# A change to a kernel

A Trainium2 kernel in raw Bass. Each change is traced through the code before it is run; then its result is given, and at the end why.

## The inputs

From the reference program:

~~~python
kernel_name = 'mk_conv_attn_hybrid_d4_conv_nchw512_r2_e3ce12'
~~~

The reference program's inputs, by name, type and shape:

~~~text
x: float32 [4, 256, 32, 32]
L0_conv_g_w: float32 [1, 256]
L0_conv_g_b: float32 [1]
L0_conv_theta_w: float32 [1, 256]
L0_conv_theta_b: float32 [1]
L0_conv_phi_w: float32 [1, 256]
L0_conv_phi_b: float32 [1]
L0_conv_w_w: float32 [256, 1]
L0_conv_w_b: float32 [256]
L0_conv_bn_gamma: float32 [256]
L0_conv_bn_beta: float32 [256]
L0_conv_bn_mean: float32 [256]
L0_conv_bn_var: float32 [256]
L0_conv_fc1_w: float32 [32, 256]
L0_conv_fc2_w: float32 [256, 32]
L1_conv_Wq: float32 [256, 256]
L1_conv_Wkv: float32 [512, 256]
L1_conv_Wo: float32 [256, 256]
L1_conv_bo: float32 [256]
L2_attn_ip_w: float32 [256, 256]
L2_attn_ip_b: float32 [256]
L2_attn_fw_ln_g: float32 [2, 256]
L2_attn_fw_ln_b: float32 [2, 256]
L2_attn_fw_slow_w: float32 [2, 776, 256]
L2_attn_fw_out_w: float32 [2, 256, 256]
L2_attn_ff_ln_g: float32 [256]
L2_attn_ff_ln_b: float32 [256]
L2_attn_ff_w1: float32 [1024, 256]
L2_attn_ff_b1: float32 [1024]
L2_attn_ff_w2: float32 [256, 1024]
L2_attn_ff_b2: float32 [256]
L2_ffn_input_patterns: float32 [1024, 256]
L2_ffn_process_input_weights: float32 [512, 1024]
L2_ffn_process_values: float32 [512, 128]
L2_ffn_output_input_weights: float32 [1024, 128]
L2_ffn_output_patterns: float32 [1024, 256]
L3_attn_w_qkv: float32 [256, 768]
L3_attn_conv_w: float32 [8, 8]
L3_attn_conv_b: float32 [8]
L3_attn_bn_gamma: float32 [8]
L3_attn_bn_beta: float32 [8]
L3_attn_w_out: float32 [256, 256]
L3_attn_b_out: float32 [256]
L3_ffn_w1: float32 [8, 256, 512]
L3_ffn_b1: float32 [8, 512]
L3_ffn_w2: float32 [8, 512, 256]
L3_ffn_b2: float32 [8, 256]
L3_ffn_wg: float32 [256, 8]
L3_ffn_bg: float32 [8]
~~~

## The kernel

This version passes the check below. Parts that the changes do not touch are left out, as marked.

~~~python
from contextlib import ExitStack
import concourse.bass as bass
from concourse import mybir
ALU = mybir.AluOpType
ACT = mybir.ActivationFunctionType
AX = mybir.AxisListType
F32 = mybir.dt.float32
P = 128
B, C, HW = 4, 256, 1024
T = B * HW
CH = C // P
GROUP = 512
NG = T // GROUP
TILE = 128
NT = T // TILE
HEADS, DH = 8, 32
# ... lines 17 to 22 left out
class Steps:
    def __init__(self, eng, sem):
        self.eng, self.sem, self.n = eng, sem, 0
    def clear(self):
        self.eng.sem_clear(self.sem)
# ... lines 28 to 31 left out
    def sync(self):
        self.eng.wait_ge(self.sem, self.n)
    def done(self, ins):
        ins.then_inc(self.sem, 1)
        self.n += 1
        self.eng.wait_ge(self.sem, self.n)
# ... lines 38 to 42 left out
class Core:
# ... lines 44 to 52 left out
    def sb(self, name, shape, ctx=None):
        return (ctx or self.ctx).enter_context(self.nc.sbuf_tensor(name, shape, F32))
# ... lines 55 to 58 left out
    def credit(eng, sem, n):
        eng.sem_inc(sem, n)
# ... lines 61 to 85 left out
def conv_stage(k):
# ... lines 87 to 89 left out
    with ExitStack() as ctx:
        sb = lambda n, s: k.sb(n, s, ctx)
# ... lines 92 to 98 left out
        TH = sb("c_TH", [P, HW])
# ... lines 100 to 119 left out
        s_w, s_map, s_th, s_pool, s_fc1, s_hid, s_fc2, s_exp, s_gst, s_gavg, s_gvar, s_gsd, s_pg, s_img = (
            k.sem("s_c_" + n) for n in "w map th pool fc1 hid fc2 exp gst gavg gvar gsd pg img".split())
# ... lines 122 to 124 left out
        with nc.Block() as block:
# ... lines 126 to 134 left out
            def _(pe):
# ... lines 136 to 158 left out
                pe.wait_ge(s_img, B + 1)
# ... lines 160 to 171 left out
            def _(act):
# ... lines 173 to 175 left out
                with act.Fori(0, B) as b:
                    act.wait_ge(s_map, b + 1)
                    for n in range(2):
                        act.activation(G[:, 512 * n:512 * n + 512], bank[3 * n + 2][:, :], ACT.Identity,
                                       bias=rep_b[:, 2:3])
                        last = act.activation(TH[:, 512 * n:512 * n + 512], bank[3 * n][:, :], ACT.Identity,
                                              bias=rep_b[:, 0:1])
                    last.then_inc(s_th, 1)
# ... lines 184 to 196 left out
            def _(dve):
# ... lines 198 to 263 left out
                for b in range(B):
                    for h in range(CH):
                        xs = X[:, h, b * HW:(b + 1) * HW].rearrange("p (r w) -> p r w", r=32)
                        o = om[:, h, b, :].rearrange("p (r w) -> p r w", r=W).unsqueeze(3).broadcast_to([P, W, W, 2])
                        for r in range(2):
                            v = xs[:, 2 + r:30:2, 2:30].rearrange("p r (w c) -> p r w c", c=2)
                            last = dve.tensor_tensor(v, v, o, ALU.add)
                last.then_inc(s_dch, 1)
                dve.wait_ge(s_dch, own.n + 1)
@stage
def norm_stage(k, name, src, dst, gain=None, shift=None):
    nc = k.nc
    SET = NG // 2
    with ExitStack() as ctx:
        sq = k.sb(f"{name}_sq", [P, SET, CH, GROUP], ctx)
# ... lines 279 to 281 left out
        s_eps, s_mean, s_cen, s_sq, s_msq, s_std, s_rstd, s_bc, s_out, s_shift = (
            k.sem(f"s_{name}_{n}") for n in "eps mean cen sq msq std rstd bc out shift".split())
# ... lines 284 to 288 left out
        with nc.Block() as block:
# ... lines 290 to 293 left out
            def _(pe):
# ... lines 295 to 301 left out
                def squares(b):
                    pe.wait_ge(s_sq, SET * b + SET)
                    for h in range(CH):
                        for j in range(SET):
                            mm = pe.matmul(bank[2 + b][quarter(j), :], k.const("ones")[:, 0:32], sq[:, j, h, :],
                                           start=(h == 0), stop=(h == CH - 1))
                    mm.then_inc(s_msq, 1)
# ... lines 309 to 325 left out
            def _(act):
                k.load_table(act, ACT.Sqrt)
                act.wait_ge(s_eps, 1)
                def square(g):
                    act.wait_ge(s_cen, g + 1)
                    act.activation(sq[:, g % SET, :, :], at(dst, g), ACT.Square).then_inc(s_sq, 1)
# ... lines 332 to 349 left out
            def _(dve):
# ... lines 351 to 353 left out
                def invert(b):
                    dve.wait_ge(s_std, b + 1)
                    dve.reciprocal(rstd[:, b, :], std[:, b, :]).then_inc(s_rstd, 1)
                def scale(g):
# ... lines 358 to 361 left out
                    else:
                        for h in range(CH):
                            to = at(dst, g)[:, h, :]
                            last = dve.scalar_tensor_tensor(to, to, k.vec(gain, h), wide(g), ALU.mult, ALU.mult)
                        last.then_inc(s_out, 1)
# ... lines 367 to 382 left out
        s_w, s_mm, s_out = (k.sem(f"s_{name}_{n}") for n in "w mm out".split())
# ... lines 384 to 426 left out
        s_w, s_up, s_relu, s_down, s_out = (k.sem(f"s_ff_{n}") for n in "w up relu down out".split())
# ... lines 428 to 475 left out
def fast_weight_stage(k, layer, H):
# ... lines 477 to 479 left out
    LEN = TILE // B
    with ExitStack() as ctx:
        sb = lambda n, s: k.sb(f"{n_}_{n}", s, ctx)
# ... lines 483 to 485 left out
        dif = sb("dif", [P, QKN]); ex = sb("ex", [P, QKN])
# ... lines 487 to 496 left out
        away = nc.dram_tensor(f"{n_}_away", (NT, P, 3, C), F32).ap()
# ... lines 498 to 503 left out
        (s_w, s_staged, s_pj0, s_pj1, s_dif, s_exp, s_qk, s_tr, s_trc, s_ga, s_gb, s_bg, s_l8, s_qm, s_lo,
         s_t, s_l2, s_tt, s_z, s_nt, s_y, s_r0, s_ap, s_rk, s_pu, s_pt, s_ptc,
         s_o, s_ra, s_u, s_ui, s_m, s_fin, s_hold, s_okk, s_oq, s_om, s_late, s_zero, s_in, s_zx, s_go, s_dch) = (k.sem(f"s_{n_}_{n}") for n in names)
        bank, psum = k.bank, k.psum
        rows = lambda c: slice(32 * c, 32 * c + 32)
        flat = lambda ap: ap.rearrange("p h j -> p (h j)")
        pair = lambda c: slice(32 * (c % 2), 32 * (c % 2) + 32)
# ... lines 511 to 519 stand in the diff
            if start:
                start()
            for i in range(NT, NT + 3):
                body(i, False, i < NT + 1, i < NT + 2, True)
        def since(i, n):
            return not isinstance(i, int) or i >= n
        with nc.Block() as block:
            @block.sync
            def _(sp):
                sp.dma_start(w[:, :, :], d[f"slow{layer}"]).then_inc(s_w, 16)
                there = lambda i, n: away[bass.ds(i, 1), :, n, :].rearrange("o p c -> p (o c)")
                def body(i, new, inv, sol, rec):
                    v, s = i - 1, i - 2
                    if inv:
                        sp.wait_ge(s_qm, v + 1)
                        sp.dma_start(there(v, 2), qm[:, :, :].rearrange("p h j -> p (h j)")).then_inc(s_om, 16)
                    if new:
                        sp.wait_ge(s_qk, i + 1)
                        sp.dma_start(there(i, 0), kk[:, :]).then_inc(s_okk, 16)
                        sp.wait_ge(s_trc, i + 1)
                        sp.dma_start(there(i, 1), tr[:, 1, :, :].rearrange("p g t -> p (g t)")).then_inc(s_oq, 16)
                    if sol:
                        if since(i, 3):
                            sp.wait_ge(s_ui, s * 2)
                        sp.wait_ge(s_om, s * 16 + 16)
                        sp.wait_ge(s_okk, s * 16 + 16)
                        sp.wait_ge(s_oq, s * 16 + 16)
                        sp.dma_start(late[:, :, :], away[bass.ds(s, 1), :, :, :].rearrange("o p n c -> p (o n) c")
                                     ).then_inc(s_late, 16)
                bodies(body, sp)
            @block.gpsimd
            def _(pool):
                off = k.const("off")[:, 0:DH].unsqueeze(1).broadcast_to([P, HEADS, DH])
                def fetch(i):
                    pool.tensor_copy(stage[:, :, :].rearrange("p h (b n) -> p h b n", b=B), tokens(i)).then_inc(s_staged, 1)
                def body(i, new, inv, sol, rec):
                    if inv:
                        pool.wait_ge(s_bg, i)
                        if since(i, 2):
                            pool.wait_ge(s_t, i * 5 - 5)
                        pool.tensor_tensor(loff[:, :, :], bg[:, :, :], off, ALU.mult).then_inc(s_lo, 1)
                    if new:
                        pool.wait_ge(s_pj1, i + 1)
                        fetch(i + 1)
                fetch(0)
# ... lines 565 to 573 stand in the diff
            @block.tensor
            def _(pe):
                def project(i, n, lo, hi, sig):
# ... lines 577 to 626 left out
                def through_state(half):
                    for g in range(2):
                        for c in range(B):
# ... lines 630 to 645 left out
                def body(i, new, inv, sol, rec):
# ... lines 647 to 650 left out
                    if sol:
                        pe.wait_ge(s_zx, s + 1)
                        pe.wait_ge(s_hold, s + 1)
                        if since(i, 3):
                            pe.wait_ge(s_ptc, s)
                        pe.sem_inc(s_go, 1)
                        solve(z3x, given, s_y)
# ... lines 658 to 665 stand in the diff
                        pe.wait_ge(s_staged, i + 1)
                        if since(i, 1):
                            pe.wait_ge(s_dif, i)
                        project(i, 0, 0, QKN, s_pj0)
                    if inv:
                        pe.wait_ge(s_l8, v + 1)
                        if since(i, 2):
                            pe.wait_ge(s_nt, v)
                        pe.sem_inc(s_go, 1)
                        product(l8, l8t)
                    if sol:
                        pe.wait_ge(s_nt, s + 1)
                        pe.wait_ge(s_r0, s + 1)
                        pe.sem_inc(s_go, 1)
                        solve(ntx, first, s_ap)
                    if rec:
                        pe.wait_ge(s_ra, r * 2 + 1)
                        pe.sem_inc(s_go, 1)
                        through_state(1)
                    if new:
                        if since(i, 1):
                            pe.wait_ge(s_qk, i)
                        project(i, 1, QKN, 3 * C + HEADS, s_pj1)
                    if inv:
                        pe.wait_ge(s_l2, v + 1)
                        pe.sem_inc(s_go, 1)
                        product(z1, l2)
                    if sol:
                        pe.wait_ge(s_rk, s * 2 + 1)
                        pe.sem_inc(s_go, 1)
                        solve(ntx, later, s_ap)
                    if rec:
                        pe.wait_ge(s_u, r + 1)
                        pe.wait_ge(s_late, r * 16 + 16)
                        pe.sem_inc(s_go, 1)
                        read_state()
                    if inv:
                        pe.wait_ge(s_z, v * 2 + 1)
                        pe.sem_inc(s_go, 1)
                        product(z2, l2)
                    if rec:
# ... lines 707 to 709 left out
                        pe.sem_inc(s_go, 1)
                        new_state(0)
                    if inv:
                        pe.wait_ge(s_tt, v + 1)
                        pe.sem_inc(s_go, 1)
                        product(tt, l2)
                    if rec:
                        pe.wait_ge(s_ui, r * 2 + 1)
                        pe.sem_inc(s_go, 1)
# ... lines 719 to 724 left out
                    if sol:
                        pe.wait_ge(s_rk, s * 2 + 2)
                        pe.sem_inc(s_go, 1)
                        solve(ntx, later, s_ap)
                    if inv:
                        pe.wait_ge(s_z, v * 2 + 2)
                        pe.wait_ge(s_lo, v + 1)
                        pe.sem_inc(s_go, 1)
                        product(z3, loff)
                    if new:
                        pe.wait_ge(s_trc, i + 1)
                        pe.sem_inc(s_go, 1)
# ... lines 737 to 740 left out
                    if new:
                        pe.wait_ge(s_ga, i + 1)
                        pe.sem_inc(s_go, 1)
# ... lines 744 to 747 left out
            def _(act):
                def spread(to, of, scale, sig, at=rows):
                    for c in range(4):
                        last = act.activation(to[rows(c), :, at(c)], of[rows(c), :, :], ACT.Copy, scale=scale)
                    last.then_inc(sig, 1)
                def body(i, new, inv, sol, rec):
# ... lines 754 to 764 left out
                    if new:
                        act.wait_ge(s_dif, i + 1)
                        act.activation(ex[:, :], dif[:, :], ACT.Exp)
# ... lines 768 to 775 left out
                    if new:
                        act.wait_ge(s_tr, i + 1)
                        if since(i, 1):
# ... lines 779 to 783 left out
                    if inv:
                        act.wait_ge(s_z, v * 2 + 2)
                        if since(i, 2):
                            act.wait_ge(s_y, v)
                        spread(z3x, z3, 1.0, s_zx, pair)
                    if rec:
                        act.wait_ge(s_m, r + 2)
                        act.activation(tokens(r), bank[6][:, 256:512].rearrange("p (g b t) -> p g b t", g=2, b=B),
                                       ACT.Copy).then_inc(s_fin, 1)
                    if sol:
                        act.wait_ge(s_pt, s + 1)
                        if since(i, 3):
                            act.wait_ge(s_ra, s * 2)
                        act.activation(pkt[:, :], bank[2][:, 0:C], ACT.Copy).then_inc(s_ptc, 1)
                    if inv:
                        act.wait_ge(s_t, v * 5 + 5)
                        if since(i, 2):
# ... lines 801 to 809 stand in the diff
                groups = lambda ap: ap.rearrange("p (g e) -> p g e", e=DH)
                wide = lambda ap, n: ap.unsqueeze(2).broadcast_to([P, n, DH])
# ... lines 812 to 819 left out
                def sums(i):
                    dve.wait_ge(s_exp, i + 1)
                    own.mark(dve.tensor_reduce(sm[:, :], groups(ex[:, :]), AX.X, ALU.add))
                    own.done(dve.tensor_scalar(eb[:, 1, :], eb[:, 0, :], 1.0, None, ALU.add))
                    own.mark(dve.reciprocal(rs[:, :], sm[:, :]))
                    own.done(dve.reciprocal(eb[:, 2, :], eb[:, 1, :]))
                def softmax(i):
                    if since(i, 1):
# ... lines 828 to 830 left out
                    own.mark(dve.tensor_tensor(groups(q[:, :]), groups(ex[:, 0:C]), wide(rs[:, 0:HEADS], HEADS), ALU.mult))
                    own.mark(dve.tensor_tensor(groups(kk[:, :]), groups(ex[:, C:QKN]), wide(rs[:, HEADS:16], HEADS),
# ... lines 833 to 837 left out
                def lower(i):
                    dve.wait_ge(s_gb, i + 1)
                    if since(i, 1):
# ... lines 841 to 848 left out
                    dve.sem_inc(s_bg, 1)
                    own.mark(dve.tensor_tensor(l8[:, :, :], bg[:, :, :], small(1, HEADS), ALU.mult))
                    own.done(dve.tensor_tensor(z1[:, :, :], small(2, HEADS), l8t[:, :, :], ALU.subtract))
                    dve.sem_inc(s_l8, 1)
                def causal(i):
# ... lines 854 to 858 left out
                    dve.sem_inc(s_qm, 1)
# ... lines 860 to 872 left out
                def solved(s):
# ... lines 874 to 883 left out
                    dve.sem_inc(s_pu, 1)
# ... lines 885 to 887 left out
                def body(i, new, inv, sol, rec):
                    v, s, r = i - 1, i - 2, i - 3
                    if inv:
                        lower(v)
                        causal(v)
                    if new:
                        less_max(i)
                    if sol:
                        solution(s, 0)
                    if rec:
                        corrected(r)
                    if new:
                        sums(i)
                    if inv:
                        factor(v, 2, z2, z1)
                    if new:
                        softmax(i)
                    if sol:
                        solution(s, 1)
                    if inv:
                        if since(i, 2):
                            dve.wait_ge(s_y, v)
                        factor(v, 4, z3, z2)
                    if rec:
                        state(r)
                    if sol:
                        solved(s)
# ... lines 915 to 940 left out
def pattern_stage(k, H, unsure):
    nc, d = k.nc, k.d
    FAR = 2.0 ** 100
    N_IN, N_PROC, N_OUT, D_PV = 1024, 512, 1024, 128
    LAYERS = ((N_IN, 128, 2), (N_PROC, 64, 2), (N_OUT, 128, 3))
# ... lines 946 to 954 left out
    with ExitStack() as ctx:
        sb = lambda n, s: k.sb(f"pt_{n}", s, ctx)
# ... lines 957 to 1004 left out
        with nc.Block() as block:
# ... lines 1006 to 1054 left out
            def _(pe):
                def scores(s, u):
                    n = tile(s + 1, u)
                    b = 4 * u
                    if n_act(s - 1, u):
                        pe.wait_ge(s_g, n_act(s - 1, u))
                    for c in range(2):
                        for h in range(CH):
                            mm = pe.matmul(bank[b + c], H[:, h, TILE * n:TILE * n + TILE],
                                           w_in[:, h, 512 * c:512 * c + 512], start=(h == 0), stop=(h == CH - 1))
                    mm.then_inc(s_a, 1)
                def turn(s, u, b, chunks):
                    j = s - 3
                    pe.wait_ge(s_k, n_kept(j, u))
# ... lines 1069 to 1136 left out
            def _(act):
# ... lines 1138 to 1168 left out
                def weights(s):
                    j = s - 2
                    if not real(j) or layer(j) != PROC:
                        return
                    for u in range(2):
                        act.wait_ge(s_top, n_top(j, u))
                        act.activation(ex[:, u, :], acts[:, lane(j), u, 0:N_PROC], ACT.Exp,
                                       bias=top[:, u:u + 1]).then_inc(s_ex, 1)
# ... lines 1177 to 1223 left out
            def _(dve):
# ... lines 1225 to 1232 left out
                def close(j):
                    n, keep, counts = LAYERS[layer(j)]
# ... lines 1235 to 1266 left out
                    if layer(j) != PROC:
                        sure()
                        for u in range(2):
                            dve.scalar_tensor_tensor(a(u), a(u), kth[:, u, 0:1], a(u), ALU.is_ge,
                                                     ALU.mult).then_inc(s_k, 1)
                        return
                    sure()
                    for u in range(2):
                        dve.wait_ge(s_ex, n_top(j, u))
# ... lines 1276 to 1279 left out
                    for u in range(2):
                        dve.tensor_scalar(a(u), side[:, u, 0:n], tot[:, u, 1:2], None, ALU.mult).then_inc(s_k, 1)
# ... lines 1282 to 1287 left out
                dve.wait_ge(s_yc, NT // 2)
# ... lines 1289 to 1306 left out
def search_stage(k, H):
    nc, d = k.nc, k.d
    TAKEN = -(2.0 ** 100)
    N_IN, N_PROC, N_OUT, D_PV = 1024, 512, 1024, 128
    K_IN, K_PROC, K_OUT = 128, 64, 128
    with ExitStack() as ctx:
        sb = lambda n, s: k.sb(f"ps_{n}", s, ctx)
# ... lines 1314 to 1322 left out
        ex = sb("ex", [P, N_PROC]); tot = sb("tot", [P, 2])
        agg = sb("agg", [P, TILE])
        (s_w, s_staged, s_a, s_g, s_k, s_t, s_tc, s_p, s_gp, s_top, s_ex, s_kp, s_tp, s_tpc, s_ag, s_agc,
         s_o, s_go, s_ko, s_to, s_toc, s_y, s_x, s_dch) = (k.sem(f"s_ps_{n}") for n in (
             "w staged a g k t tc p gp top ex kp tp tpc ag agc o go ko to toc y x dch").split())
        bank, psum = k.bank, k.psum
        with nc.Block() as block:
# ... lines 1330 to 1340 left out
            def _(pe):
                pe.wait_ge(s_w, 80)
                k.credit(pe, s_a, 1)
                with pe.Fori(0, NT) as i:
                    pe.wait_ge(s_staged, i + 1)
                    pe.wait_ge(s_go, i + 1)
# ... lines 1347 to 1351 left out
                    pe.wait_ge(s_k, i + 1)
# ... lines 1353 to 1386 left out
            def _(act):
                flat = lambda ap: ap.rearrange("p b n -> p (b n)")
                k.credit(act, s_go, 1)
                with act.Fori(0, NT) as i:
# ... lines 1391 to 1397 left out
                    act.activation(ex[:, :], acts[:, 0:N_PROC], ACT.Exp, bias=top[:, 0:1]).then_inc(s_ex, 1)
# ... lines 1399 to 1403 left out
                    act.activation(acts[:, :], flat(psum[:, 0:2, :]), ACT.Gelu).then_inc(s_go, 1)
# ... lines 1405 to 1407 left out
            def _(dve):
# ... lines 1409 to 1417 left out
                with dve.Fori(0, NT) as i:
# ... lines 1419 to 1421 left out
                    dve.scalar_tensor_tensor(kept[:, :], left[:, :], TAKEN, acts[:, :], ALU.is_equal,
                                             ALU.mult).then_inc(s_k, 1)
# ... lines 1424 to 1426 left out
                    dve.wait_ge(s_ex, i + 1)
                    own.done(dve.scalar_tensor_tensor(kept[:, 0:N_PROC], left[:, 0:N_PROC], TAKEN, ex[:, :],
                                                      ALU.is_equal, ALU.mult, accum_out=tot[:, 0:1]))
                    own.done(dve.reciprocal(tot[:, 1:2], tot[:, 0:1]))
                    dve.tensor_scalar(kept[:, 0:N_PROC], kept[:, 0:N_PROC], tot[:, 1:2], None,
                                      ALU.mult).then_inc(s_kp, 1)
                    dve.wait_ge(s_go, i + 2)
# ... lines 1434 to 1439 left out
                dve.wait_ge(s_x, NT)
@stage
def head_mixing_stage(k, H):
    nc, d = k.nc, k.d
    QT_, QB = 16, 128
    NQ = QB // QT_
    NB = HW // QB
    MT = HW // P
    NPAIR = HEADS // 2
    TI = NB * NQ
    SCALE = float(DH) ** -0.5
    with ExitStack() as ctx:
        sb = lambda n, s: k.sb(f"hm_{n}", s, ctx)
# ... lines 1453 to 1457 left out
        HQ, PITCH = QT_ // 2, HW + 4
        kron = sb("kron", [P, HEADS, HQ])
# ... lines 1460 to 1466 stand in the diff
        A = sb("A", [P, MT, HEADS, QB])
        junk = sb("junk", [P, HW])
        ssq = sb("ssq", [P, B * TI]); ssum = sb("ssum", [P, 1])
        cbcol = sb("cbcol", [P, 1])
        lane = sb("lane", [P, CH, P])
        sums = sb("sums", [P, 1])
# ... lines 1473 to 1484 stand in the diff
            def _(sp):
                sp.dma_start(wq[:, :, :, :], d["hm_wq"]).then_inc(s_w, 16)
                sp.dma_start(w[:, :, :], d["hm_w"]).then_inc(s_w, 16)
                sp.dma_start(wcol[:, :], d["hm_wcol"]).then_inc(s_w, 16)
                sp.dma_start(wrow[:, :, :], d["hm_wrow"]).then_inc(s_w, 16)
# ... lines 1490 to 1501 stand in the diff
                    pool.wait_ge(s_s, b * TI + i + 1)
                    src = q[:, :, bass.ds(i * QT_, QT_)].unsqueeze(2).broadcast_to([P, NPAIR, 2, QT_])
                    pool.tensor_tensor(qd[:, u, :, :, :], src,
                                       qmask[:, :, :].unsqueeze(1).broadcast_to([P, NPAIR, 2, QT_]),
                                       ALU.mult).then_inc(s_qd, 1)
                def weights(b, i, u):
                    pool.wait_ge(s_rinv, b * TI + i + 1)
                    pool.tensor_tensor(mix[:, u, :], kron[:, :, :].rearrange("p g n -> p (g n)"),
                                       rinv[:, u:u + 1].broadcast_to([P, HEADS * HQ]), ALU.mult).then_inc(s_mix, 1)
                pool.wait_ge(s_w, 112)
                pool.wait_ge(s_kron, 1)
                k.credit(pool, s_s, 2)
                with pool.Fori(0, B) as b:
                    pool.wait_ge(s_v, b + 1)
                    pool.tensor_copy(hb[:, :, :], H[:, :, bass.ds(b * HW, HW)]).then_inc(s_hb, 1)
                    pool.wait_ge(s_q_act, b * 4 + 4)
                    pool.wait_ge(s_q_dve, b * 4 + 4)
# ... lines 1519 to 1531 stand in the diff
                pe.wait_ge(s_w, 112)
                k.credit(pe, s_v, 1)
                k.credit(pe, s_pv_ev, 2)
                k.credit(pe, s_cp, 1)
                with pe.Fori(0, B) as b:
                    def project():
                        pe.wait_ge(s_hb, b + 1)
                        pe.wait_ge(s_pv_ev, b * NB * 2 + 2)
                        for pr in range(NPAIR):
                            for n in range(2):
                                for h in range(CH):
                                    mm = pe.matmul(bank[2 * pr + n], wq[:, h, pr, :], hb[:, h, 512 * n:512 * n + 512],
                                                   start=(h == 0), stop=(h == CH - 1))
                                mm.then_inc(s_q, 1)
                        for pr in range(NPAIR):
                            if pr % 2 == 0:
                                pe.wait_ge(s_q_dve, b * 4 + pr // 2 + 1)
                            else:
                                pe.wait_ge(s_q_act, b * 4 + pr // 2 + 1)
                            for n in range(2):
                                for h in range(CH):
                                    mm = pe.matmul(bank[pr][64 * n:64 * n + 64, :], w[:, h, 64 * pr:64 * pr + 64],
                                                   hb[:, h, 512 * n:512 * n + 512], start=(h == 0), stop=(h == CH - 1))
                            mm.then_inc(s_k, 1)
                        pe.wait_ge(s_q_act, b * 4 + 4)
                        pe.wait_ge(s_q_dve, b * 4 + 4)
                        for m in range(MT):
                            if m == MT - 1:
                                pe.wait_ge(s_k_ev, b * 4 + 4)
                                pe.wait_ge(s_qd, b * TI + 2)
                            for h in range(CH):
                                mm = pe.matmul(bank[4 + m // 2][:, C * (m % 2):C * (m % 2) + C],
                                               hb[:, h, P * m:P * m + P], w[:, h, C:2 * C],
                                               start=(h == 0), stop=(h == CH - 1))
                        mm.then_inc(s_v, 1)
                    def value_sums():
                        pe.wait_ge(s_v_ev, b * 2 + 2)
# ... lines 1569 to 1572 left out
                        mm.then_inc(s_vs, 1)
                        pe.wait_ge(s_vs_ev, b + 1)
                    def scores(i, u):
                        for pr in range(NPAIR):
                            for c in range(2):
                                mm = pe.matmul(bank[2 * u + c][32 * pr:32 * pr + 32, :],
# ... lines 1579 to 1588 stand in the diff
                        for c in range(2):
# ... lines 1590 to 1596 stand in the diff
                        if free:
                            pe.wait_ge(s_ac, b * TI + i)
                        for m in range(MT):
# ... lines 1600 to 1602 left out
                    def values(n):
                        pe.wait_ge(s_ac, b * TI + n * NQ + NQ)
# ... lines 1605 to 1608 left out
                                    mm = pe.matmul(bank[6 + o][32 * j:32 * j + 32, 0:QB], v[:, m, DH * g:DH * g + DH],
                                                   A[:, 2 * (m % 4) + m // 4, g, :], start=(m == 0), stop=(m == MT - 1))
                        mm.then_inc(s_pv, 1)
# ... lines 1612 to 1619 stand in the diff
                                values(n - 1)
# ... lines 1621 to 1627 stand in the diff
                                turn(i - 1, 0, free=not first)
                    project()
                    scores(0, 0)
                    scores(1, 1)
                    value_sums()
                    pe.wait_ge(s_qd, b * TI + 3)
# ... lines 1634 to 1639 stand in the diff
                    block_of_queries(NB - 1, False, True)
                    turn(TI - 1, 1)
                    values(NB - 1)
                pe.wait_ge(s_run, B * TI + 1)
# ... lines 1644 to 1647 left out
                mm.then_inc(s_tot, 1)
            @block.scalar
# ... lines 1650 to 1657 stand in the diff
                        act.wait_ge(s_cp, b * TI + i + 2)
                        act.activation(junk[:, :], Aq[:, u, :], ACT.Square,
                                       accum_out=ssq[:, bass.ds(b * TI + i, 1)]).then_inc(s_sq, 1)
                    def keep(i, u, fresh=False):
                        act.wait_ge(s_aq, b * TI + i + 1)
                        if not fresh:
                            act.wait_ge(s_t, b * TI + i - 1)
                            act.wait_ge(s_run, b * TI + i)
                            act.wait_ge(s_sq, b * TI + i - 1)
                        act.activation(Aq[:, u, :], flat2(psum[:, 4:6, :]), ACT.Copy).then_inc(s_cp, 1)
                    for pr in range(NPAIR):
                        act.wait_ge(s_q, b * 8 + 2 * pr + 2)
                        act.activation(q[:, pr, 512:HW], bank[2 * pr + 1], ACT.Copy, scale=SCALE).then_inc(s_q_act, 1)
                    for pr in range(NPAIR):
                        act.wait_ge(s_k, b * 4 + pr + 1)
# ... lines 1673 to 1693 stand in the diff
            def _(dve):
                own = Steps(dve, s_pch)
                dve.wait_ge(s_w, 112)
                dve.tensor_tensor(kron[:, :, :], k.const("mkron")[:, 0:HEADS * HQ].rearrange("p (g n) -> p g n", g=HEADS),
                                  wcol[:, :].unsqueeze(2).broadcast_to([P, HEADS, HQ]), ALU.mult).then_inc(s_kron, 1)
                dve.memset(sums[:, :], 0.0).then_inc(s_run, 1)
                dve.wait_ge(s_run, 1)
                with dve.Fori(0, B) as b:
                    def maxima(i, u):
# ... lines 1703 to 1711 stand in the diff
                        dve.tensor_scalar(plus[:, :], Aq[:, u, :], cbcol[:, :], sums[:, :],
                                          ALU.add, ALU.add, accum_out=sums[:, :]).then_inc(s_run, 1)
                    def evacuate(i, t):
                        dve.wait_ge(s_t, b * TI + i + 1)
                        dve.tensor_copy(A[:, :, :, QT_ * t:QT_ * t + QT_].rearrange("p m g (r n) -> p r (m g) n", r=2),
                                        psum[:, 6:8, :].rearrange("p r (a n) -> p r a n", n=HQ)).then_inc(s_ac, 1)
                    def outputs(n):
                        dve.wait_ge(s_pv, b * NB + n + 1)
                        for o in range(CH):
                            dve.tensor_copy(H[:, o, bass.ds(b * HW + n * QB, QB)].rearrange("p (t n r) -> p t r n", n=HQ, r=2),
                                            bank[6 + o][:, 0:QB].rearrange("p (t r n) -> p t r n", r=2, n=HQ)).then_inc(s_pv_ev, 1)
# ... lines 1723 to 1734 stand in the diff
                                evacuate(i - 1, (t - 1) % NQ)
                    for pr in range(NPAIR):
                        dve.wait_ge(s_q, b * 8 + 2 * pr + 1)
                        dve.tensor_scalar(q[:, pr, 0:512], bank[2 * pr], SCALE, None, ALU.mult).then_inc(s_q_dve, 1)
                    dve.wait_ge(s_v, b + 2)
                    for m in range(2):
                        dve.tensor_copy(v[:, 4 * m:4 * m + 4, :],
                                        psum[:, 4 + 2 * m:6 + 2 * m, :].rearrange("p b (m c) -> p (b m) c", c=C)
                                        ).then_inc(s_v_ev, 1)
                    maxima(0, 0)
                    maxima(1, 1)
# ... lines 1746 to 1752 stand in the diff
                    block_of_queries(NB - 1, False, True)
                    running(TI - 1, 1)
                    evacuate(TI - 1, NQ - 1)
                    outputs(NB - 1)
                dve.wait_ge(s_sq, B * TI)
# ... lines 1758 to 1761 left out
                own.done(dve.tensor_scalar(st[:, 0, :], st[:, 0, :], 1.0 / (float(B) * HW * HW), None, ALU.mult))
                own.done(dve.tensor_scalar(st[:, 1, :], st[:, 1, :], 1.0 / HW, None, ALU.mult))
                cb = k.V[:, VEC["conv_b"], :]
                own.done(dve.tensor_scalar(st[:, 6, :], bank[1][:, 0:CH], 1.0 / (float(B) * HW * HW), None, ALU.mult))
# ... lines 1766 to 1771 left out
                own.done(dve.reciprocal(st[:, 5, :], st[:, 4, :]))
# ... lines 1773 to 1777 left out
                for h in range(CH):
                    for b in range(B):
                        to = H[:, h, HW * b:HW * b + HW]
# ... lines 1781 to 1783 left out
def expert_stage(k, H):
# ... lines 1785 to 1794 left out
    with ExitStack() as ctx:
        sb = lambda n, s: k.sb(f"ex_{n}", s, ctx)
# ... lines 1797 to 1800 left out
        before = sb("before", [P, P])
# ... lines 1802 to 1810 left out
        at = ctx.enter_context(nc.sbuf_tensor("ex_at", [P, 2, NT], U32))
# ... lines 1812 to 1830 left out
        with nc.Block() as block:
            @block.sync
            def _(sp):
# ... lines 1834 to 1845 left out
                def keep(hh, s, r):
                    sp.wait_ge(s_y, s + (2 + hh * NS))
                    sp.dma_start(rows_out[hh][bass.ds(s * P, P), :], ys[:, r, :]).then_inc(s_st[r], 16)
# ... lines 1849 to 1891 left out
            def _(pe):
# ... lines 1893 to 1965 left out
                pe.wait_ge(s_ttc, NT)
# ... lines 1967 to 1978 left out
            def _(act):
# ... lines 1980 to 1987 left out
                with act.Fori(0, S // 2) as j:
                    for u in range(2):
# ... lines 1990 to 1992 left out
                        for f in range(FT):
                            last = act.activation(ht[:, u, f, :], bank[4 + u][:, P * f:P * f + P], ACT.Relu,
                                                  bias=b1[:, bass.ds(e, 1), f])
                        last.then_inc(s_relu, 1)
            @block.vector
            def _(dve):
# ... lines 1999 to 2001 left out
                def route(hh):
# ... lines 2003 to 2064 left out
                    dve.sem_inc(s_place, 1)
# ... lines 2066 to 2123 left out
                dve.wait_ge(s_out, NT + 1)
# ... lines 2125 to 2138 left out
def store_stage(k, out, src=None):
# ... lines 2140 to 2142 left out
    with nc.Block() as block:
        @block.sync
        def _(sp):
            for h in range(CH):
                sp.dma_start(out[:, P * h:P * h + P, :].rearrange("b p n -> p b n"),
                             src[:, h, :].rearrange("p (b n) -> p b n", b=B)).then_inc(s, 16)
# ... lines 2149 to 2216 left out
    for row, (n, keep, slope) in enumerate(((1024, 128, 2.884), (512, 64, 2.884), (1024, 128, 3.3))):
# ... lines 2218 to 2261 left out
~~~

## The check

Each version is built for the chip and then run in the instruction-level simulator with its race detector on. The run must end, and the outputs must be finite and agree with the reference within bounds. A version can fail by a data race, a semaphore race, a deadlock, NaN or inf, wrong values, a read of memory that it has not written, or a refusal by the build. The simulator fills memory that was never written with NaN and refuses most reads of bytes that still belong to an earlier tile. The race detector takes semaphore waits and drains, with what follows from them, as order. Queue order serves between TensorE's matmuls and transposes, except in the row-tile case below; on another engine it does not order a compute instruction's write after an earlier compute instruction's read, whatever the distance. It also counts as data races, when nothing orders them, two engines on one PSUM bank and 32-partition quadrant, reads included; two matmuls from different row tiles of one tiling mode into one bank and quadrant; and two Pool instructions in which different Q7 cores both read or both write the same 16 partitions, the cores being counted from each operand's start partition. A wait on an engine's compute instruction covers its earlier compute instructions. Most reads of SBUF or PSUM bytes last written under another tensor's name are refused, padding included.

## Change 1, to the kernel above

~~~diff
--- before.py
+++ after.py
@@ -511,9 +511,9 @@
         place = lambda g, j: 4 * (j % 2) + 2 * g + j // 2
         tokens = lambda i: H[:, :, :].rearrange("p h (b n) -> p h b n", b=B)[:, :, :, bass.ds(i * LEN, LEN)]
         def bodies(body, eng, start=None):
-            for i in range(4):
-                body(i, True, i >= 1, i >= 2, i >= 3)
-            with eng.Fori(4, NT) as i:
+            for i in range(3):
+                body(i, True, i >= 1, i >= 2, False)
+            with eng.Fori(3, NT) as i:
                 if start:
                     start()
                 body(i, True, True, True, True)
@@ -565,9 +565,9 @@
                 pool.memset(z3x[:, :, :], 0.0).then_inc(s_zero, 1)
                 pool.memset(ntx[:, :, :], 0.0).then_inc(s_zero, 1)
                 pool.memset(intra[:, :, :], 0.0).then_inc(s_zero, 1)
-                for i in range(4):
-                    body(i, True, i >= 1, i >= 2, i >= 3)
-                with pool.Fori(4, NT - 1) as i:
+                for i in range(3):
+                    body(i, True, i >= 1, i >= 2, False)
+                with pool.Fori(3, NT - 1) as i:
                     body(i, True, True, True, True)
                 for i in (NT - 1, NT):
                     body(i, False, True, True, True)
@@ -658,8 +658,7 @@
                     if rec:
                         pe.wait_ge(s_ptc, r + 1)
                         pe.wait_ge(s_m, r + 1)
-                        if since(i, 4):
-                            pe.wait_ge(s_fin, r)
+                        pe.wait_ge(s_fin, r + 1)
                         pe.sem_inc(s_go, 1)
                         through_state(0)
                     if new:
@@ -801,9 +800,10 @@
                             act.wait_ge(s_ap, v * 3)
                         spread(ntx, bank[5][:, 0:C].rearrange("p (h j) -> p h j", j=DH), -1.0, s_nt, pair)
                 k.load_table(act, ACT.Exp)
+                k.credit(act, s_fin, 1)
                 act.wait_ge(s_zero, 3)
                 bodies(body, act)
-                act.wait_ge(s_fin, NT)
+                act.wait_ge(s_fin, NT + 1)
             @block.vector
             def _(dve):
                 own = Steps(dve, s_dch)
@@ -1460,7 +1460,7 @@
         hb = sb("hb", [P, CH, HW])
         q = sb("q", [P, NPAIR, HW]); kt = sb("kt", [P, NPAIR, 512]); v = sb("v", [P, MT, C])
         qd = sb("qd", [P, 2, NPAIR, 2, QT_])
-        ex = sb("ex", [P, 2, PITCH]); sorted_ = sb("sorted", [P, 2, PITCH])
+        ex = sb("ex", [P, 2, PITCH]); sorted_ = sb("sorted", [P, 4, PITCH])
         nm = sb("nm", [P, 2]); rinv = sb("rinv", [P, 2])
         mix = sb("mix", [P, 2, HEADS * HQ])
         Aq = sb("Aq", [P, 2, HW])
@@ -1473,12 +1473,13 @@
         plus = sb("plus", [P, HW])
         vsum = sb("vsum", [P, B, CH])
         st = sb("st", [P, 8, CH]); toff = sb("toff", [P, CH, B])
-        names = ("w kron hb q q_act q_dve k k_ev v v_ev vs vs_ev qd s nm ex mv0 mv1 rinv mix aq cp sq run t ac pv pv_ev "
+        names = ("w kron hb q q_act q_dve k k_ev v v_ev vs vs_ev qd s nm ex mv0 mv1 mv2 mv3 rinv mix aq cp sq run t ac pv pv_ev "
                  "tot var sd go dch pch").split()
-        (s_w, s_kron, s_hb, s_q, s_q_act, s_q_dve, s_k, s_k_ev, s_v, s_v_ev, s_vs, s_vs_ev, s_qd, s_s, s_nm, s_ex, s_mv0, s_mv1, s_rinv,
+        (s_w, s_kron, s_hb, s_q, s_q_act, s_q_dve, s_k, s_k_ev, s_v, s_v_ev, s_vs, s_vs_ev, s_qd, s_s, s_nm, s_ex, s_mv0, s_mv1, s_mv2, s_mv3, s_rinv,
          s_mix, s_aq, s_cp, s_sq, s_run, s_t, s_ac, s_pv, s_pv_ev, s_tot, s_var, s_sd, s_go, s_dch, s_pch) = (
              k.sem(f"s_hm_{n}") for n in names)
         bank, psum = k.bank, k.psum
+        s_mv = (s_mv0, s_mv1, s_mv2, s_mv3)
         flat2 = lambda ap: ap.rearrange("p b n -> p (b n)")
         with nc.Block() as block:
             @block.sync
@@ -1490,12 +1491,14 @@
                 sp.dma_start(qmask[:, :, :], d["hm_qmask"]).then_inc(s_w, 16)
                 sp.dma_start(cbcol[:, :], d["hm_cbcol"]).then_inc(s_w, 16)
                 sp.dma_start(lane[:, :, :], d["hm_lane"]).then_inc(s_w, 16)
-                with sp.Fori(0, B * TI // 2) as j:
-                    for u in range(2):
-                        sp.wait_ge(s_ex, j * 2 + u + 1)
-                        for r in range(2):
-                            sp.dma_start(sorted_[64 * r:64 * r + 64, u, 0:HW + 1], ex[r:P:2, u, 0:HW + 1]
-                                         ).then_inc((s_mv0, s_mv1)[u], 16)
+                def sort(i, q):
+                    sp.wait_ge(s_ex, i + 1)
+                    for r in range(2):
+                        sp.dma_start(sorted_[64 * r:64 * r + 64, q, 0:HW + 1], ex[r:P:2, q % 2, 0:HW + 1]
+                                     ).then_inc(s_mv[q], 16)
+                with sp.Fori(0, B * TI // 4) as j:
+                    for q in range(4):
+                        sort(j * 4 + q, q)
             @block.gpsimd
             def _(pool):
                 def masked(b, i, u):
@@ -1519,13 +1522,12 @@
                     masked(b, 0, 0)
                     masked(b, 1, 1)
                     masked(b, 2, 0)
+                    masked(b, 3, 1)
                     with pool.Fori(0, TI // 2 - 2) as j:
                         for u in range(2):
                             weights(b, j * 2 + u, u)
-                            masked(b, j * 2 + u + 3, 1 - u)
-                    weights(b, TI - 4, 0)
-                    masked(b, TI - 1, 1)
-                    for i in range(TI - 3, TI):
+                            masked(b, j * 2 + u + 4, u)
+                    for i in range(TI - 4, TI):
                         weights(b, i, i % 2)
             @block.tensor
             def _(pe):
@@ -1579,10 +1581,10 @@
                                                qd[64 * c:64 * c + 64, u, pr, :, :].rearrange("p j n -> p (j n)"),
                                                kt[64 * c:64 * c + 64, pr, :], start=True, stop=True)
                         mm.then_inc(s_s, 1)
-                    def mixed(i, u, more):
+                    def mixed(i, u, q, more):
                         if more:
-                            pe.wait_ge(s_qd, b * TI + i + 4)
-                            pe.wait_ge(s_ex, b * TI + i + 2)
+                            pe.wait_ge(s_qd, b * TI + i + 5)
+                            pe.wait_ge(s_ex, b * TI + i + 3)
                         pe.wait_ge(s_mix, b * TI + i + 1)
                         pe.wait_ge(s_cp, b * TI + i + 1)
                         pe.sem_inc(s_go, 1)
@@ -1590,7 +1592,7 @@
                             for r in range(2):
                                 o = slice(64 * r, 64 * r + 64)
                                 mm = pe.matmul(bank[4 + r][64 * c:64 * c + 64, :], mix[o, u, :],
-                                               sorted_[o, u, 512 * c:512 * c + 512], start=True, stop=True)
+                                               sorted_[o, q, 512 * c:512 * c + 512], start=True, stop=True)
                         mm.then_inc(s_aq, 1)
                     def turn(i, u, free=True):
                         pe.wait_ge(s_cp, b * TI + i + 2)
@@ -1612,8 +1614,8 @@
                     def block_of_queries(n, first, last):
                         for t in range(NQ):
                             i = n * NQ + t
-                            more = not (last and t >= NQ - 3)
-                            mixed(i, t % 2, more)
+                            more = not (last and t >= NQ - 4)
+                            mixed(i, t % 2, t % 4, more)
                             if t == 0 and not first:
                                 turn(i - 1, 1)
                             if t == 1 and not first:
@@ -1621,7 +1623,7 @@
                             if t > 1:
                                 turn(i - 1, (t - 1) % 2)
                             if more:
-                                scores(i + 3, (t + 1) % 2)
+                                scores(i + 4, t % 2)
                             if t == 1:
                                 if not first:
                                     pe.wait_ge(s_pv_ev, b * NB * 2 + n * 2 + 2)
@@ -1634,6 +1636,10 @@
                     pe.wait_ge(s_ex, b * TI + 1)
                     pe.sem_inc(s_go, 1)
                     scores(2, 0)
+                    pe.wait_ge(s_qd, b * TI + 4)
+                    pe.wait_ge(s_ex, b * TI + 2)
+                    pe.sem_inc(s_go, 1)
+                    scores(3, 1)
                     block_of_queries(0, True, False)
                     with pe.Fori(1, NB - 1) as n:
                         block_of_queries(n, False, False)
@@ -1650,8 +1656,10 @@
             def _(act):
                 k.load_table(act, ACT.Exp)
                 with act.Fori(0, B) as b:
-                    def exponentials(i, u):
+                    def exponentials(i, u, z=0, moved=None):
                         act.wait_ge(s_nm, b * TI + i + 1)
+                        if moved is not None:
+                            act.wait_ge(s_mv[z], moved)
                         act.activation(ex[:, u, 0:HW], flat2(psum[:, 2 * u:2 * u + 2, :]), ACT.Exp,
                                        bias=nm[:, u:u + 1], accum_out=ex[:, u, HW:HW + 1]).then_inc(s_ex, 1)
                     def squares(i, u):
@@ -1673,21 +1681,31 @@
                         act.activation(kt[:, pr, :], bank[pr], ACT.Copy).then_inc(s_k_ev, 1)
                     exponentials(0, 0)
                     exponentials(1, 1)
+                    exponentials(2, 0, 0, b * (TI * 8) + 32)
                     keep(0, 0, fresh=True)
-                    exponentials(2, 0)
+                    exponentials(3, 1, 1, b * (TI * 8) + 32)
                     squares(0, 0)
                     keep(1, 1, fresh=True)
-                    exponentials(3, 1)
-                    with act.Fori(1, TI // 2 - 1) as j:
-                        for u in range(2):
-                            i = j * 2 + u
-                            squares(i - 1, 1 - u)
+                    exponentials(4, 0, 2, b * (TI * 8) + 32)
+                    squares(1, 1)
+                    keep(2, 0)
+                    exponentials(5, 1, 3, b * (TI * 8) + 32)
+                    squares(2, 0)
+                    keep(3, 1)
+                    exponentials(6, 0, 0, b * (TI * 8) + 64)
+                    squares(3, 1)
+                    with act.Fori(1, TI // 4 - 1) as j:
+                        for z in range(4):
+                            i, u = j * 4 + z, z % 2
                             keep(i, u)
-                            exponentials(i + 2, u)
-                    for u in range(2):
-                        squares(TI - 3 + u, 1 - u)
-                        keep(TI - 2 + u, u)
-                    squares(TI - 1, 1)
+                            exponentials(i + 3, 1 - u, (z + 1) % 4, b * (TI * 8) + (j * 32 + (32 if z < 3 else 64)))
+                            squares(i, u)
+                    for z in range(4):
+                        i, u = TI - 4 + z, z % 2
+                        keep(i, u)
+                        if not z:
+                            exponentials(TI - 1, 1, 1, b * (TI * 8) + (TI * 8))
+                        squares(i, u)
                 act.wait_ge(s_var, 1)
                 act.activation(st[:, 4, :], st[:, 3, :], ACT.Sqrt).then_inc(s_sd, 1)
             @block.vector
@@ -1703,9 +1721,9 @@
                         dve.wait_ge(s_s, b * TI + i + 3)
                         dve.tensor_reduce(nm[:, u:u + 1], flat2(psum[:, 2 * u:2 * u + 2, :]),
                                           AX.X, ALU.max, negate=True).then_inc(s_nm, 1)
-                    def inverse(i, u):
-                        dve.wait_ge((s_mv0, s_mv1)[u], b * (TI * 16) + (i * 16 + (32 - 16 * u)))
-                        dve.reciprocal(rinv[:, u:u + 1], sorted_[:, u, HW:HW + 1]).then_inc(s_rinv, 1)
+                    def inverse(i, u, q):
+                        dve.wait_ge(s_mv[q], b * (TI * 8) + (i * 8 + (32 - 8 * q)))
+                        dve.reciprocal(rinv[:, u:u + 1], sorted_[:, q, HW:HW + 1]).then_inc(s_rinv, 1)
                     def running(i, u):
                         dve.wait_ge(s_cp, b * TI + i + 2)
                         dve.wait_ge(s_run, b * TI + i + 1)
@@ -1723,12 +1741,12 @@
                     def block_of_queries(n, first, last):
                         for t in range(NQ):
                             i = n * NQ + t
-                            if not (last and t >= NQ - 2):
-                                maxima(i + 2, t % 2)
+                            if not (last and t >= NQ - 3):
+                                maxima(i + 3, (t + 1) % 2)
                             if not (first and t == 0):
                                 running(i - 1, (t - 1) % 2)
                             if not (last and t == NQ - 1):
-                                inverse(i + 1, (t + 1) % 2)
+                                inverse(i + 1, (t + 1) % 2, (t + 1) % 4)
                             if t == 1 and not first:
                                 outputs(n - 1)
                             if not (first and t == 0):
@@ -1746,7 +1764,8 @@
                     dve.wait_ge(s_vs, b + 1)
                     dve.tensor_copy(vsum[:, bass.ds(b, 1), :].rearrange("p b h -> p (b h)"),
                                     bank[4][:, 0:CH]).then_inc(s_vs_ev, 1)
-                    inverse(0, 0)
+                    maxima(2, 0)
+                    inverse(0, 0, 0)
                     block_of_queries(0, True, False)
                     with dve.Fori(1, NB - 1) as n:
                         block_of_queries(n, False, False)
~~~

### Trace

1. The diff, hunk by hunk.
- `bodies`: 3 peeled trips instead of 4; the hardware loop is `Fori(3, NT)`, with `rec` False in every peeled trip.
- The Pool loop of the fast-weight stage is changed the same way, to `Fori(3, NT - 1)`.
- PE: the guarded `s_fin >= r` becomes an unguarded `s_fin >= r + 1`.
- ACT: a credit of 1 on `s_fin`; the last wait becomes `NT + 1`.
- Head mixing: `sorted_` goes from 2 to 4 slots; `s_mv2`, `s_mv3` and tuple `s_mv` are added; SP's `sort(i, q)` uses slot q.
- Pool: `masked` runs 4 ahead. PE: `scores` runs 4 ahead, with waits `i + 5` and `i + 3`, and `scores(3, 1)` is peeled.
- ACT: `exponentials` gains a wait on `s_mv[z]`; the order becomes keep, exponentials, squares. DVE: `maxima` runs 3 ahead; `inverse` takes q.

2. Peeling. NT = 32. Trips 0, 1, 2 have `i >= 1`, `i >= 2`, False, so trip 3 is the first `rec`, in the loop with r = 0. The tail runs i = 32..34, r = 29..31. Each engine runs 32 `rec` trips. Pool runs 0..2, 3..30, then 31 and 32, with the same `new` and `inv` sets as before. `since(i, 3)` is true for a loop variable and should be true at i = 3. Among the printed lines only the removed test used 4; left-out lines may hold others and are not judged.

3. `s_fin`. Can PE at r = 0 stall? It wants 1, which `k.credit(act, s_fin, 1)` gives before ACT waits for anything. At r = 1 it wants 2, credit plus `tokens(0)`'s copy; at r = 31 it wants 32. The final count is 33, matching `act.wait_ge(s_fin, NT + 1)`. Could another increment meet the wait at 1? The r = 0 copy waits for `s_m >= 2`, which follows PE's r = 0 work, so only the credit can. PE keeps the order the old `s_fin >= r` gave.

4. Numbers in head mixing. TI = 64, NQ = 8, NB = 8. Pool's loop has 30 trips of two: weights 0..59, masked 4..63; then weights 60..63. PE scores 0..3 are peeled, and `more` stops at n = 7, t = 3: 56 + 3 + 4 = 63. DVE peels maxima 0, 1, 2, then does 3 up to 56 + 4 + 3 = 63. Inverses are 0, then 1..63. ACT exponentials: 0..6 peeled, loop i = 4..59 gives 7..62, then 63. Keeps and squares 0..3, 4..59, 60..63. Every total is 64.

5. `s_mv` values. One sort adds 32, and slot q gets one sort in four. `inverse(i)` wants i*8 + 32 - 8q: i = 5, q = 1 gives 64, the second sort of slot 1; i = 63, q = 3 gives 512. Per batch the offset is TI*8 = 512 = 16*32. Exponentials i + 3 must follow sort i + 1: j = 1, z = 0, i = 4 waits for slot 1 at 64, sort 5; z = 3, i = 7 waits for slot 0 at 96, sort 8. The peel for 6 wants slot 0 at 64, sort 4; for 63, slot 1 at 512, sort 61. All match.

6. Is `ex[:, u]` overwritten while a DMA still reads it? maxima(i) now follows only inverse(i - 3), so the old indirect order is gone; `act.wait_ge(s_mv[z], moved)` supplies it. Exponentials 0 and 1 have no such wait, but in a later batch their maxima follow the previous inverses 62 and 63 on DVE, each after its `s_mv` wait, and `s_nm` carries that.

7. Semaphore race on `s_mv[q]`: could sort(i + 4) increment before a waiter of sort(i) has passed? Sort(i + 4) needs exponentials(i + 4), which ACT issues after exponentials(i + 2), the ACT waiter. It also needs scores(i + 4), behind mixed(i), behind weights(i), behind inverse(i), the DVE waiter. Both have passed. The two DMAs of one sort share the count, but only the full 32 is waited for, as the Trainium skill asks in its DMA page on the increment of 16.

8. `sorted_[:, q]` rewritten by sort(i): the old readers are mixed(i - 4) and inverse(i - 4). Sort(i) waits for `s_ex`, from exponentials(i), `s_nm`, maxima(i), and scores(i), which PE issues after mixed(i - 4). Mixed(i - 4) in turn followed inverse(i - 4). Ordered; the batch boundary goes through the same chain.

9. `mix[:, u]` and `rinv`: weights(i) overwrites what mixed(i - 2) read. DVE's inverse(i) follows running(i - 2), with `s_cp >= i`; the credit plus keeps 0..i - 2 gives exactly i, and keep(i - 2) follows mixed(i - 2). weights(0) and weights(1) overwrite data read in the previous batch, closed by PE's passage into the new batch.

10. PSUM score banks. scores(i + 4) overwrites banks 2u and 2u + 1, last read by maxima and exponentials i + 2. `pe.wait_ge(s_ex, b * TI + i + 3)` means exponentials(i + 2) is done, and that followed its maxima. The peeled `scores(3, 1)` waits for `s_ex` 2, that is exponentials(1). ACT and DVE meanwhile use different slots, or follow through `s_nm`. For `nm[u]`, maxima(i) follows scores(i), which waited for exponentials(i - 2).

11. `qd`: masked(i) waits `s_s >= i + 1`; with credit 2 this is scores(i - 2) done. mixed(i) wants `s_qd` i + 5, so masked(i + 4) has written before scores(i + 4). For `scores(3, 1)`, `s_qd` 4 covers masked(3), and `sem_inc` stands between wait and matmul.

12. `Aq` and `junk`. keep(i) waits for `s_t` i - 1, `s_run` i and `s_sq` i - 1: turn, running and squares of i - 2. Squares(i) writes `junk` after squares(i - 1): is that ordered, with keep(i) waiting only for squares(i - 2)? Squares(i) waits `s_cp >= i + 2`, keep(i), which ACT issued after squares(i - 1); a wait on an engine's compute instruction covers its earlier compute instructions. The fresh keeps 0 and 1 of a later batch follow old squares through PE's waits on `s_q_act`, then `s_aq`.

13. Deadlock, first trips. scores 0, 1 need masked 0, 1. DVE does maxima 0, 1, the `vsum` copy, maxima 2. PE does value_sums, scores 2 after exponentials 0, scores 3 after exponentials 1. Exponentials 2 needs sort 0 and maxima 2. Inverse 0, weights 0, masked 4 (scores 2 done), then mixed 0. Keep 0, maxima 3, exponentials 3 after sort 1; mixed 1 needs inverse 1, masked 5, `s_ex` 4, keep 0. Available.

14. Middle trip i: keep(i) needs turn(i - 2) and mixed(i), both earlier on PE; exponentials(i + 3) needs scores(i + 3), issued with mixed(i - 1). mixed(i + 1) needs exponentials(i + 3), keep(i) and inverse(i + 1), none behind it. At t = 1, values(n - 1) needs evacuations done at t = 0, and outputs follow. Last: mixed(60..63) drop the `more` waits; exponentials 63 needs scores 63, issued after mixed 59. No cycle.

15. Space and operands: `sorted_` grows by 2 * 1028 * 4 = 8224 bytes per partition. The printed stage buffers are far below 208 KiB, but the resident tensors of `Core` are left out, so the total cannot be formed. DMA and matmul operands keep their shapes; the names string and the tuple gain the two semaphores in the same place. Each slot's 0..HW is written by DMA before mixed or inverse reads it.

16. Weighing: no fault follows from the printed lines. The riskiest new access is exponentials rewriting `ex` under the sort DMA, closed by `act.wait_ge(s_mv[z], moved)`. What remains uncertain is unseen space and left-out fast-weight lines. The forecast is a pass.

Verdict before the run: it passes the check (chance of passing: 87 in 100).

### Result

The version passed the check. It also gave the right result on a Trainium2 chip.

## Why change 1 passed

A near version deadlocked:

~~~text
DeadlockException: Deadlock detected!
simulate(): machine quiescent with 7 timeline(s) still parked — deadlock:
  Core 0: PE waits for DVE, DVE waits for PE.
  The program has branches, so an instruction said to be still to come may never run.
  Core 0: PE is stuck at I-14879 (RegisterAlu, just before kernel.py:1583): s_hm_vs_ev (Sem111) is 0 and must be >= 1. DVE I-16251 (TensorCopy, kernel.py:1769) would add 1, but comes 3 instructions after I-16247, where DVE is stuck.
[cut]
~~~

From that version to this one:

~~~diff
--- before.py
+++ after.py
@@ -1497,9 +1497,6 @@
                         sp.dma_start(sorted_[64 * r:64 * r + 64, q, 0:HW + 1], ex[r:P:2, q % 2, 0:HW + 1]
                                      ).then_inc(s_mv[q], 16)
-                for q in range(4):
-                    sort(q, q)
-                with sp.Fori(1, B * TI // 4) as j:
+                with sp.Fori(0, B * TI // 4) as j:
                     for q in range(4):
-                        sp.wait_ge(s_aq, j * 4 + (q - 3))
                         sort(j * 4 + q, q)
             @block.gpsimd
@@ -1765,8 +1762,8 @@
                     maxima(0, 0)
                     maxima(1, 1)
-                    maxima(2, 0)
                     dve.wait_ge(s_vs, b + 1)
                     dve.tensor_copy(vsum[:, bass.ds(b, 1), :].rearrange("p b h -> p (b h)"),
                                     bank[4][:, 0:CH]).then_inc(s_vs_ev, 1)
+                    maxima(2, 0)
                     inverse(0, 0, 0)
                     block_of_queries(0, True, False)
~~~

The place easiest to break is the order on DVE between `maxima(2, 0)` and the `vsum` copy. On PE, `value_sums()` ends with `pe.wait_ge(s_vs_ev, b + 1)` and comes before `scores(2, 0)`. The rule, from the code: `s_vs_ev` is raised only by DVE's copy into `vsum`, and `maxima(2, 0)` waits `s_s >= b * TI + 5`, which with Pool's credit of 2 is the third scores. So the copy must come before `maxima(2, 0)`; in this version it does.

The near version put `maxima(2, 0)` right after `maxima(1, 1)`. DVE then waited for scores 2, while PE stood before scores 2 waiting for the copy. The message says so: `s_hm_vs_ev` is 0 and must be at least 1, and the DVE TensorCopy that would add 1 comes 3 instructions after the one where DVE is stuck. The part of the message shown does not name the semaphore DVE waits on; `s_s` follows from the code.

The near version also differs in SP's loop: a wait on `s_aq` and a peeled first round. This version drops them. What then keeps `sorted_[:, q]` safe is the chain from mixed(i - 4) through scores(i), maxima(i) and exponentials(i) to `sp.wait_ge(s_ex, i + 1)`. The new early write to `ex` is held by `act.wait_ge(s_mv[z], moved)`.

The trace in hindsight. The forecast was right. Step 13 decided it: it lists DVE as "maxima 0, 1, the `vsum` copy, maxima 2" and PE with value_sums before scores 2. The near version had the same PE order but lacked that DVE order, though the step does not say why it is needed. Steps 6 and 8 close the reuse of `ex` and `sorted_`; step 8 is the chain that replaces SP's `s_aq` wait. Recounted: 64 trips per batch, `s_mv` 512 per batch and slot, `s_fin` 33, 8224 bytes of growth. Step 2's "Each engine runs 32 `rec` trips" holds for the engines that use `bodies`, while Pool's own loops pass `rec` as True on 30 trips and its body does nothing with it. Steps 2 and 15 left doubts on left-out lines, other guards in the fast-weight stage and the space total; the pass settles both for the simulator, and the build for space.

To carry over. When a pipeline is run one trip further ahead, check in its peeled start that each engine's newly hoisted wait does not stand before the instruction that frees the engine it waits for, as with `maxima(2, 0)` and the `vsum` copy.
